# # Hand-synchronised sandwich block (LN, attention, LN, residual, LN, gated ternary FFN, LN, residual) in Bass with split float32r matmuls and a cross-block software pipeline

A Trainium2 kernel in raw Bass, reviewed for correctness before it was run.

## The reference

~~~python
import numpy as np
import jax
import jax.numpy as jnp
def _softmax(x, axis=-1):
    return jax.nn.softmax(x, axis=axis)
def _gelu(x):
    return jax.nn.gelu(x, approximate=True)
def _silu(x):
    return jax.nn.silu(x)
def _sigmoid(x):
    return jax.nn.sigmoid(x)
def _layernorm(x, axis=-1, eps=1e-05):
    m = jnp.mean(x, axis=axis, keepdims=True)
    v = jnp.var(x, axis=axis, keepdims=True)
    return (x - m) / jnp.sqrt(v + eps)
def _scatter_add(tgt, idx, src, axis=0):
    return tgt.at[idx].add(src)
def _segment_sum(src, seg, n):
    return jax.ops.segment_sum(src, seg, n)
kernel_name = 'mk_sandwich_d1_jaxref_r8_614a85'
def setup_inputs(seed: int=0):
    np.random.seed(seed)
    _w = jnp.asarray
    def _L0_attn_setup():
        import jax, jax.numpy as jnp
        import numpy as np
        DIM = 128
        key = jax.random.key(seed)
        kx, kw = jax.random.split(key)
        x = jax.random.normal(kx, (4, 256, DIM), dtype=jnp.float32)
        W_qkv = jax.random.normal(kw, (3 * DIM, DIM), dtype=jnp.float32) * DIM ** (-0.5)
        return {'x': x, 'W_qkv': W_qkv}
    _L0_attn_in = _L0_attn_setup()
    def _L0_ffn_setup():
        import jax, jax.numpy as jnp
        import numpy as np
        D_IN, D_HID = (128, 512)
        def _ternary(key, shape):
            return jax.random.randint(key, shape, -1, 2).astype(jnp.float32)
        def _tlin(x, w, s):
            return jnp.einsum('bsi,oi->bso', x, w) * s
        key = jax.random.key(seed)
        ks = jax.random.split(key, 12)
        inv = lambda fan: 1.0 / np.sqrt(fan).astype(np.float32)
        return {'x': jax.random.normal(ks[0], (4, 256, D_IN), dtype=jnp.float32), 'w1_w': _ternary(ks[1], (D_HID, D_IN)), 'w1_s': jax.random.uniform(ks[2], (D_HID,), dtype=jnp.float32) * inv(D_IN), 'w2_w': _ternary(ks[3], (D_HID, D_IN)), 'w2_s': jax.random.uniform(ks[4], (D_HID,), dtype=jnp.float32) * inv(D_IN), 'h1_w': _ternary(ks[5], (D_HID, D_HID)), 'h1_s': jax.random.uniform(ks[6], (D_HID,), dtype=jnp.float32) * inv(D_HID), 'h2_w': _ternary(ks[7], (D_HID, D_HID)), 'h2_s': jax.random.uniform(ks[8], (D_HID,), dtype=jnp.float32) * inv(D_HID), 'w3_w': _ternary(ks[9], (D_IN, D_HID)), 'w3_s': jax.random.uniform(ks[10], (D_IN,), dtype=jnp.float32) * inv(D_HID)}
    _L0_ffn_in = _L0_ffn_setup()
    _d = {'L0_attn_x': _L0_attn_in['x'], 'L0_attn_W_qkv': _L0_attn_in['W_qkv'], 'L0_ffn_w1_w': _L0_ffn_in['w1_w'], 'L0_ffn_w1_s': _L0_ffn_in['w1_s'], 'L0_ffn_w2_w': _L0_ffn_in['w2_w'], 'L0_ffn_w2_s': _L0_ffn_in['w2_s'], 'L0_ffn_h1_w': _L0_ffn_in['h1_w'], 'L0_ffn_h1_s': _L0_ffn_in['h1_s'], 'L0_ffn_h2_w': _L0_ffn_in['h2_w'], 'L0_ffn_h2_s': _L0_ffn_in['h2_s'], 'L0_ffn_w3_w': _L0_ffn_in['w3_w'], 'L0_ffn_w3_s': _L0_ffn_in['w3_s']}
    _x0 = _d['L0_attn_x']
    _d['L0_attn_x'] = jax.random.normal(jax.random.fold_in(jax.random.key(seed), 1), (8, 256, 128), dtype=_x0.dtype)
    del _x0
    return _d
def reference(L0_attn_x, L0_attn_W_qkv, L0_ffn_w1_w, L0_ffn_w1_s, L0_ffn_w2_w, L0_ffn_w2_s, L0_ffn_h1_w, L0_ffn_h1_s, L0_ffn_h2_w, L0_ffn_h2_s, L0_ffn_w3_w, L0_ffn_w3_s):
    def _L0_attn_ref(x, W_qkv):
        import jax, jax.numpy as jnp
        import numpy as np
        DIM = 128
        qkv = jnp.einsum('bnd,ed->bne', x, W_qkv)
        B, N, _ = qkv.shape
        qkv = qkv.reshape(B, N, 3, DIM).transpose(2, 0, 1, 3)
        q, k, v = (qkv[0], qkv[1], qkv[2])
        scale = DIM ** (-0.5)
        attn = jnp.einsum('bnd,bmd->bnm', q * scale, k)
        attn = jax.nn.softmax(attn, axis=-1)
        out = jnp.einsum('bnm,bmd->bnd', attn, v)
        return out
    def _L0_ffn_ref(x, w1_w, w1_s, w2_w, w2_s, h1_w, h1_s, h2_w, h2_s, w3_w, w3_s):
        import jax, jax.numpy as jnp
        import numpy as np
        D_IN, D_HID = (128, 512)
        def _ternary(key, shape):
            return jax.random.randint(key, shape, -1, 2).astype(jnp.float32)
        def _tlin(x, w, s):
            return jnp.einsum('bsi,oi->bso', x, w) * s
        h = jax.nn.silu(_tlin(x, w1_w, w1_s)) * _tlin(x, w2_w, w2_s)
        h = jax.nn.gelu(_tlin(h, h1_w, h1_s), approximate=False)
        h = jax.nn.gelu(_tlin(h, h2_w, h2_s), approximate=False)
        return _tlin(h, w3_w, w3_s)
    x = L0_attn_x
    x = x + _layernorm(_L0_attn_ref(_layernorm(x, axis=-1), L0_attn_W_qkv), axis=-1)
    x = x + _layernorm(_L0_ffn_ref(_layernorm(x, axis=-1), L0_ffn_w1_w, L0_ffn_w1_s, L0_ffn_w2_w, L0_ffn_w2_s, L0_ffn_h1_w, L0_ffn_h1_s, L0_ffn_h2_w, L0_ffn_h2_s, L0_ffn_w3_w, L0_ffn_w3_s), axis=-1)
    return x
_drawn_inputs = setup_inputs
def setup_inputs(seed=0):
    import zlib
    import numpy as np
    out = dict(_drawn_inputs(seed))
    spreads = {}
    factors = {}
    for name, (base, spread) in spreads.items():
        noise = np.random.default_rng([zlib.crc32(name.encode()), seed]).standard_normal(out[name].shape)
        drawn = base * np.exp(spread * noise) if base else spread * noise
        out[name] = jnp.asarray(drawn.astype(out[name].dtype))
    for name, factor in factors.items():
        out[name] = (out[name] * factor).astype(out[name].dtype)
    return out
~~~

## The kernel

A first version; none has passed the check yet.

The kernel runs the whole layer on chip for 2048 tokens, in four blocks of two batches, with each engine's program written out and ordered by about eighty semaphores. Every large matmul uses float32r operands split into a high and a low part, and three partial products recover near-fp32 accuracy. Wq and Wk are folded into one 128x128 matrix, and the softmax division is folded into the following layernorm through `eps_s2`. The front half of blocks b+1 and b+2 is interleaved with the FFN of block b, so that four F banks and four A banks cover all of PSUM.

~~~python
from contextlib import ExitStack
import numpy as np
import concourse.bass as bass
from concourse import mybir
P = 128
BATCHES, SEQ, D = 8, 256, 128
HID = 512
TILES = BATCHES * SEQ // P
TB = 4
TOK = TB * P
BLOCKS = TILES // TB
KT = HID // P
EPS = 1e-5
SCALE = float(D) ** -0.5
S_W1, S_W2, S_H1, S_H2, S_W3 = 0, KT, 2 * KT, 3 * KT, 4 * KT
N_SCALES = 4 * KT + 1
def sandwich_kernel(nc, x, w_attn, w12, h1, h2, w3, scales, out):
    f32, f32r = mybir.dt.float32, mybir.dt.float32r
    ACT, ALU = mybir.ActivationFunctionType, mybir.AluOpType
    AX = mybir.AxisListType.X
    x_view = x.rearrange("g (p j) d -> p g (j d)", j=2)
    out_view = out.rearrange("g (p j) d -> p g (j d)", j=2)
    ctx = ExitStack()
    with ctx:
        def sb(name, shape, dt=f32):
            return ctx.enter_context(nc.sbuf_tensor(name, shape, dt))
        def bank(name):
            return ctx.enter_context(nc.psum_tensor(name, [P, 512], f32))
        def sem(name):
            return ctx.enter_context(nc.semaphore(name))
        wa_raw = sb("wa_raw", [P, 3 * D])
        w12_raw = sb("w12_raw", [P, 2 * HID])
        h1_raw, h2_raw = sb("h1_raw", [P, KT, HID]), sb("h2_raw", [P, KT, HID])
        w3_raw = sb("w3_raw", [P, KT * D])
        sc = sb("sc", [P, N_SCALES])
        qk = sb("qk", [P, D])
        qk_hi, qk_lo = sb("qk_hi", [P, D], f32r), sb("qk_lo", [P, D], f32r)
        wv_hi, wv_lo = sb("wv_hi", [P, D], f32r), sb("wv_lo", [P, D], f32r)
        w12_hi, w12_lo = sb("w12_hi", [P, 2 * HID], f32r), sb("w12_lo", [P, 2 * HID], f32r)
        h1_hi, h1_lo = sb("h1_hi", [P, KT, HID], f32r), sb("h1_lo", [P, KT, HID], f32r)
        h2_hi, h2_lo = sb("h2_hi", [P, KT, HID], f32r), sb("h2_lo", [P, KT, HID], f32r)
        w3_hi, w3_lo = sb("w3_hi", [P, KT * D], f32r), sb("w3_lo", [P, KT * D], f32r)
        ident = sb("ident", [P, P])
        minus_half = sb("minus_half", [P, TB])
        xs = sb("xs", [P, TILES, D])
        x1 = sb("x1", [P, TILES, D])
        outs = sb("outs", [P, TILES, D])
        xn = sb("xn", [P, TB, D])
        xn2 = sb("xn2", [P, TB, D])
        probs = sb("probs", [P, TB, SEQ])
        y_n = sb("y_n", [P, TB, D])
        v_hi, v_lo = sb("v_hi", [P, TB, D], f32r), sb("v_lo", [P, TB, D], f32r)
        stats = sb("stats", [P, 4, TB, 6])
        mv = sb("mv", [P, 4, TB, 2])
        ve = sb("ve", [P, 4, TB])
        rstd = sb("rstd", [P, 4, TB])
        neg_max = sb("neg_max", [P, TB])
        sums = sb("sums", [P, TB])
        eps_s2 = sb("eps_s2", [P, TB])
        o_shift = sb("o_shift", [P, TILES])
        y_shift = sb("y_shift", [P, TB])
        LN_X, LN_O, LN_X1, LN_Y = range(4)
        xT_hi, xT_lo = sb("xT_hi", [P, TOK], f32r), sb("xT_lo", [P, TOK], f32r)
        gT_hi, gT_lo = sb("gT_hi", [P, TOK], f32r), sb("gT_lo", [P, TOK], f32r)
        pT_hi, pT_lo = sb("pT_hi", [P, 2, TOK], f32r), sb("pT_lo", [P, 2, TOK], f32r)
        x2T_hi, x2T_lo = sb("x2T_hi", [P, TOK], f32r), sb("x2T_lo", [P, TOK], f32r)
        silu1 = sb("silu1", [P, 2, TOK])
        act_full = sb("act_full", [P, 4, TOK])
        a1_hi, a1_lo = sb("a1_hi", [P, KT, TOK], f32r), sb("a1_lo", [P, KT, TOK], f32r)
        a2_hi, a2_lo = sb("a2_hi", [P, KT, TOK], f32r), sb("a2_lo", [P, KT, TOK], f32r)
        a3_hi, a3_lo = sb("a3_hi", [P, KT, TOK], f32r), sb("a3_lo", [P, KT, TOK], f32r)
        yT = sb("yT", [P, TOK])
        F = [bank(f"F{i}") for i in range(4)]
        A = [bank(f"A{i}") for i in range(4)]
        x_loaded = [sem(f"x_loaded{b}") for b in range(BLOCKS)]
        wa_loaded, w12_loaded, sc_loaded = sem("wa_loaded"), sem("w12_loaded"), sem("sc_loaded")
        h1_loaded, h2_loaded, w3_loaded = sem("h1_loaded"), sem("h2_loaded"), sem("w3_loaded")
        zeroed, ident_ready = sem("zeroed"), sem("ident_ready")
        qk_summed, qk_copied, qk_split, qk_ready = sem("qk_summed"), sem("qk_copied"), sem("qk_split"), sem("qk_ready")
        wv_split, wv_ready = sem("wv_split"), sem("wv_ready")
        w12_split, w12_ready = sem("w12_split"), sem("w12_ready")
        h1_split, h1_ready = sem("h1_split"), sem("h1_ready")
        h2_split, h2_ready = sem("h2_split"), sem("h2_ready")
        w3_split, w3_ready = sem("w3_split"), sem("w3_ready")
        chain = sem("vector_chain")
        var_ready = [sem(f"var_ready{i}") for i in range(4)]
        rstd_ready = [sem(f"rstd_ready{i}") for i in range(4)]
        xn_ready, xT_in_psum, xT_hi_ready, xT_ready = sem("xn_ready"), sem("xT_in_psum"), sem("xT_hi_ready"), sem("xT_ready")
        gT_in_psum, gT_hi_ready, gT_ready = sem("gT_in_psum"), sem("gT_hi_ready"), sem("gT_ready")
        v_in_psum, v_hi_ready, v_ready = sem("v_in_psum"), sem("v_hi_ready"), sem("v_ready")
        scores_ready, max_ready, probs_ready, sums_ready = sem("scores_ready"), sem("max_ready"), sem("probs_ready"), sem("sums_ready")
        pT_in_psum, pT_hi_ready, pT_ready = sem("pT_in_psum"), sem("pT_hi_ready"), sem("pT_ready")
        o_in_psum, x1_ready, xn2_ready = sem("o_in_psum"), sem("x1_ready"), sem("xn2_ready")
        x2T_in_psum, x2T_hi_ready, x2T_ready = sem("x2T_in_psum"), sem("x2T_hi_ready"), sem("x2T_ready")
        up_in_psum, silu_ready, a1_full, a1_hi_ready, a1_ready = sem("up_in_psum"), sem("silu_ready"), sem("a1_full"), sem("a1_hi_ready"), sem("a1_ready")
        h1_in_psum, a2_full, a2_hi_ready, a2_ready = sem("h1_in_psum"), sem("a2_full"), sem("a2_hi_ready"), sem("a2_ready")
        h2_in_psum, a3_full, a3_hi_ready, a3_ready = sem("h2_in_psum"), sem("a3_full"), sem("a3_hi_ready"), sem("a3_ready")
        yT_in_psum, yT_ready, y_in_psum = sem("yT_in_psum"), sem("yT_ready"), sem("y_in_psum")
        y_shift_ready, yn_ready, out_ready, out_stored = sem("y_shift_ready"), sem("yn_ready"), sem("out_ready"), sem("out_stored")
        block = ctx.enter_context(nc.Block())
        @block.sync
        def _(sp):
            def load_x(b):
                sp.dma_start(xs[:, TB * b:TB * (b + 1), :].rearrange("p (g j) d -> p g (j d)", j=2),
                             x_view[:, 2 * b:2 * b + 2, :]).then_inc(x_loaded[b], 16)
            load_x(0)
            sp.dma_start(wa_raw[:, :], w_attn).then_inc(wa_loaded, 16)
            load_x(1)
            sp.dma_start(w12_raw[:, :], w12).then_inc(w12_loaded, 16)
            sp.dma_start(sc[:, :], scales).then_inc(sc_loaded, 16)
            sp.dma_start(h1_raw[:, :, :], h1.rearrange("(k p) o -> p k o", p=P)).then_inc(h1_loaded, 16)
            load_x(2)
            sp.dma_start(h2_raw[:, :, :], h2.rearrange("(k p) o -> p k o", p=P)).then_inc(h2_loaded, 16)
            load_x(3)
            sp.dma_start(w3_raw[:, :], w3).then_inc(w3_loaded, 16)
            for b in range(BLOCKS):
                sp.wait_ge(out_ready, b + 1)
                sp.dma_start(out_view[:, 2 * b:2 * b + 2, :],
                             outs[:, TB * b:TB * (b + 1), :].rearrange("p (g j) d -> p g (j d)", j=2)).then_inc(out_stored, 16)
            sp.wait_ge(out_stored, 16 * BLOCKS)
        @block.gpsimd
        def _(pool):
            nc.gpsimd.memset(ident[:, :], 0.0).then_inc(zeroed, 1)
            nc.gpsimd.memset(minus_half[:, :], -0.5).then_inc(zeroed, 1)
            pool.wait_ge(zeroed, 2)
            nc.gpsimd.affine_select(out=ident[:, :], in_=ident[:, :], compare_op=ALU.not_equal, fill=1.0, base=0,
                                    pattern=[[-1, P]], channel_multiplier=1).then_inc(ident_ready, 1)
            def rsqrt(ln, b):
                pool.wait_ge(var_ready[ln], b + 1)
                nc.gpsimd.tensor_tensor(rstd[:, ln, :], ve[:, ln, :], minus_half[:, :], ALU.pow).then_inc(rstd_ready[ln], 1)
            def split_weights(raw, hi, loaded, split):
                pool.wait_ge(loaded, 16)
                nc.gpsimd.tensor_copy(hi, raw).then_inc(split, 1)
            def hi_part(b, o, full, dst, full_sem, hi_sem, used_sem, uses):
                if b > 0 and o == 0:
                    pool.wait_ge(used_sem, uses * b)
                pool.wait_ge(full_sem, KT * b + o + 1)
                nc.gpsimd.tensor_copy(dst[:, o, :], full).then_inc(hi_sem, 1)
            def last_add(b):
                pool.wait_ge(yn_ready, TB * (b + 1))
                pool.wait_ge(x1_ready, b + 1)
                nc.gpsimd.tensor_tensor(outs[:, TB * b:TB * (b + 1), :], y_n[:, :, :],
                                        x1[:, TB * b:TB * (b + 1), :], ALU.add).then_inc(out_ready, 1)
            rsqrt(LN_X, 0)
            rsqrt(LN_X, 1)
            for k in range(KT):
                split_weights(h1_raw[:, k, :], h1_hi[:, k, :], h1_loaded, h1_split)
            rsqrt(LN_O, 0)
            rsqrt(LN_X1, 0)
            for k in range(KT):
                split_weights(h2_raw[:, k, :], h2_hi[:, k, :], h2_loaded, h2_split)
            split_weights(w3_raw[:, :], w3_hi[:, :], w3_loaded, w3_split)
            for o in range(KT):
                hi_part(0, o, act_full[:, o, :], a1_hi, a1_full, a1_hi_ready, h1_in_psum, KT)
            for b in range(BLOCKS):
                for o in range(2):
                    hi_part(b, o, act_full[:, o, :], a2_hi, a2_full, a2_hi_ready, h2_in_psum, KT)
                if b + 1 < BLOCKS:
                    rsqrt(LN_O, b + 1)
                    rsqrt(LN_X1, b + 1)
                for o in range(2, KT):
                    hi_part(b, o, act_full[:, o, :], a2_hi, a2_full, a2_hi_ready, h2_in_psum, KT)
                if b + 2 < BLOCKS:
                    rsqrt(LN_X, b + 2)
                for o in range(KT):
                    hi_part(b, o, act_full[:, o, :], a3_hi, a3_full, a3_hi_ready, yT_in_psum, 1)
                if b + 1 < BLOCKS:
                    for o in range(KT):
                        hi_part(b + 1, o, act_full[:, o, :], a1_hi, a1_full, a1_hi_ready, h1_in_psum, KT)
                rsqrt(LN_Y, b)
                last_add(b)
        @block.scalar
        def _(act):
            def hi_from_psum(dst, src, ready, n, done):
                act.wait_ge(ready, n)
                nc.scalar.activation(dst, src, ACT.Copy).then_inc(done, 1)
            def exps(b):
                for t in range(TB):
                    g, j = divmod(t, 2)
                    if j == 0:
                        act.wait_ge(max_ready, 2 * b + g + 1)
                    if b > 0 and t == 0:
                        act.wait_ge(pT_in_psum, 2 * b)
                        act.wait_ge(x1_ready, b)
                    nc.scalar.activation(probs[:, t, :], S_BANK[g][:, j * SEQ:(j + 1) * SEQ], ACT.Exp,
                                         bias=neg_max[:, t:t + 1], accum_out=sums[:, t:t + 1]).then_inc(probs_ready, 1)
            def front(b, part):
                if part == 0:
                    if b > 0:
                        act.wait_ge(scores_ready, 2 * b)
                    hi_from_psum(xT_hi[:, :], A[0][:, :], xT_in_psum, b + 1, xT_hi_ready)
                else:
                    hi_from_psum(gT_hi[:, :], A[1][:, :], gT_in_psum, b + 1, gT_hi_ready)
                    if b > 0:
                        act.wait_ge(o_in_psum, b)
                    hi_from_psum(v_hi[:, :, :], A[2][:, :], v_in_psum, b + 1, v_hi_ready)
            def probs_hi(b):
                for g in range(2):
                    if b > 0 and g == 0:
                        act.wait_ge(o_in_psum, b)
                    hi_from_psum(pT_hi[:, g, :], PT_BANK[g][:, :], pT_in_psum, 2 * b + g + 1, pT_hi_ready)
            def x2T(b):
                if b > 0:
                    act.wait_ge(up_in_psum, KT * b)
                hi_from_psum(x2T_hi[:, :], A[3][:, :], x2T_in_psum, b + 1, x2T_hi_ready)
            def silus(b):
                for o in range(KT):
                    act.wait_ge(up_in_psum, KT * b + o + 1)
                    if KT * b + o >= 2:
                        act.wait_ge(a1_full, KT * b + o - 1)
                    nc.scalar.activation(silu1[:, o % 2, :], F[2 * (o % 2)][:, :], ACT.Silu,
                                         scale=sc[:, S_W1 + o:S_W1 + o + 1]).then_inc(silu_ready, 1)
            def gelu(b, o, first_scale, in_psum, slot_free, done):
                act.wait_ge(in_psum, KT * b + o + 1)
                act.wait_ge(slot_free, KT * b + o + 1)
                nc.scalar.activation(act_full[:, o, :], F[o][:, :], ACT.Gelu,
                                     scale=sc[:, first_scale + o:first_scale + o + 1]).then_inc(done, 1)
            def finish(b):
                act.wait_ge(yT_in_psum, b + 1)
                if b > 0:
                    act.wait_ge(y_in_psum, b)
                nc.scalar.activation(yT[:, :], A[1][:, :], ACT.Copy, scale=sc[:, S_W3:S_W3 + 1]).then_inc(yT_ready, 1)
                act.wait_ge(y_shift_ready, b + 1)
                if b > 0:
                    act.wait_ge(out_ready, b)
                for t in range(TB):
                    nc.scalar.activation(y_n[:, t, :], A[2][:, t * D:(t + 1) * D], ACT.Identity,
                                         bias=y_shift[:, t:t + 1], scale=rstd[:, LN_Y, t:t + 1]).then_inc(yn_ready, 1)
            S_BANK = (A[3], A[0])
            PT_BANK = (A[3], A[1])
            act.wait_ge(qk_summed, 1)
            nc.scalar.activation(qk[:, :], F[0][:, 0:D], ACT.Copy, scale=SCALE).then_inc(qk_copied, 1)
            act.wait_ge(w12_loaded, 16)
            nc.scalar.activation(w12_hi[:, :], w12_raw[:, :], ACT.Copy).then_inc(w12_split, 1)
            act.wait_ge(sc_loaded, 16)
            front(0, 0)
            front(0, 1)
            exps(0)
            probs_hi(0)
            x2T(0)
            front(1, 0)
            front(1, 1)
            silus(0)
            for b in range(BLOCKS):
                if b + 1 < BLOCKS:
                    exps(b + 1)
                    probs_hi(b + 1)
                for o in range(KT):
                    gelu(b, o, S_H1, h1_in_psum, a1_ready, a2_full)
                if b + 1 < BLOCKS:
                    x2T(b + 1)
                gelu(b, 0, S_H2, h2_in_psum, a2_ready, a3_full)
                if b + 2 < BLOCKS:
                    front(b + 2, 0)
                gelu(b, 1, S_H2, h2_in_psum, a2_ready, a3_full)
                if b + 2 < BLOCKS:
                    front(b + 2, 1)
                gelu(b, 2, S_H2, h2_in_psum, a2_ready, a3_full)
                gelu(b, 3, S_H2, h2_in_psum, a2_ready, a3_full)
                if b + 1 < BLOCKS:
                    silus(b + 1)
                finish(b)
        @block.vector
        def _(dve):
            links = [0]
            def link(ins):
                links[0] += 1
                ins.then_inc(chain, 1)
                dve.wait_ge(chain, links[0])
            def lo_part(dst, full, hi, hi_sem, n, done):
                dve.wait_ge(hi_sem, n)
                nc.vector.tensor_tensor(dst, full, hi.bitcast(f32), ALU.subtract).then_inc(done, 1)
            def statistics(ln, tiles):
                for t in range(TB):
                    last = nc.vector.bn_stats(stats[:, ln, t, :], tiles(t))
                link(last)
                for t in range(TB):
                    last = nc.vector.bn_aggr(mv[:, ln, t, :], stats[:, ln, t, :])
                link(last)
            def x_norm(b):
                if b > 0:
                    dve.wait_ge(xT_in_psum, b)
                dve.wait_ge(x_loaded[b], 16)
                statistics(LN_X, lambda t: xs[:, TB * b + t, :])
                nc.vector.tensor_scalar(ve[:, LN_X, :], mv[:, LN_X, :, 1], EPS, None, ALU.add).then_inc(var_ready[LN_X], 1)
                normalise(b, LN_X, lambda t: xs[:, TB * b + t, :], xn, xn_ready)
            def normalise(b, ln, src, dst, done):
                dve.wait_ge(rstd_ready[ln], b + 1)
                for t in range(TB):
                    nc.vector.tensor_scalar(dst[:, t, :], src(t), mv[:, ln, t, 0:1], rstd[:, ln, t:t + 1],
                                            ALU.subtract, ALU.mult).then_inc(done, 1)
            def maxima(b):
                for g, s in enumerate((A[3], A[0])):
                    dve.wait_ge(scores_ready, 2 * b + g + 1)
                    if b > 0 and g == 0:
                        dve.wait_ge(probs_ready, TB * b)
                    nc.vector.tensor_reduce(neg_max[:, 2 * g:2 * g + 2], s[:, :].rearrange("p (j m) -> p j m", j=2),
                                            AX, ALU.max, negate=True).then_inc(max_ready, 1)
            def xT_part(b):
                lo_part(xT_lo[:, :], A[0][:, :], xT_hi[:, :], xT_hi_ready, b + 1, xT_ready)
            def gv_part(b):
                lo_part(gT_lo[:, :], A[1][:, :], gT_hi[:, :], gT_hi_ready, b + 1, gT_ready)
                lo_part(v_lo[:, :, :], A[2][:, :].rearrange("p (t d) -> p t d", t=TB), v_hi[:, :, :], v_hi_ready, b + 1, v_ready)
            def probs_lo(b):
                dve.wait_ge(probs_ready, TB * (b + 1))
                nc.vector.scalar_tensor_tensor(eps_s2[:, :], sums[:, :], EPS, sums[:, :], ALU.mult, ALU.mult).then_inc(sums_ready, 1)
                for g, s in enumerate((A[3], A[1])):
                    lo_part(pT_lo[:, g, :], s[:, :], pT_hi[:, g, :], pT_hi_ready, 2 * b + g + 1, pT_ready)
            def attention_out(b):
                dve.wait_ge(o_in_psum, b + 1)
                o = lambda t: A[2][:, t * D:(t + 1) * D]
                statistics(LN_O, o)
                dve.wait_ge(sums_ready, b + 1)
                nc.vector.tensor_tensor(ve[:, LN_O, :], mv[:, LN_O, :, 1], eps_s2[:, :], ALU.add).then_inc(var_ready[LN_O], 1)
                dve.wait_ge(rstd_ready[LN_O], b + 1)
                for t in range(TB):
                    last = nc.vector.scalar_tensor_tensor(x1[:, TB * b + t, :], o(t), rstd[:, LN_O, t:t + 1], xs[:, TB * b + t, :],
                                                          ALU.mult, ALU.add)
                last.then_inc(x1_ready, 1)
                nc.vector.tensor_tensor(o_shift[:, TB * b:TB * (b + 1)], mv[:, LN_O, :, 0], rstd[:, LN_O, :], ALU.mult)
                dve.wait_ge(x1_ready, b + 1)
                x1t = lambda t: x1[:, TB * b + t, :]
                statistics(LN_X1, x1t)
                nc.vector.tensor_scalar(ve[:, LN_X1, :], mv[:, LN_X1, :, 1], EPS, None, ALU.add).then_inc(var_ready[LN_X1], 1)
                if b > 0:
                    dve.wait_ge(x2T_in_psum, b)
                normalise(b, LN_X1, x1t, xn2, xn2_ready)
            def x2T_part(b):
                lo_part(x2T_lo[:, :], A[3][:, :], x2T_hi[:, :], x2T_hi_ready, b + 1, x2T_ready)
            def gated(b, o):
                dve.wait_ge(silu_ready, KT * b + o + 1)
                if b > 0:
                    dve.wait_ge(a3_ready, KT * (b - 1) + o + 1)
                nc.vector.scalar_tensor_tensor(act_full[:, o, :], F[2 * (o % 2) + 1][:, :], sc[:, S_W2 + o:S_W2 + o + 1],
                                               silu1[:, o % 2, :], ALU.mult, ALU.mult).then_inc(a1_full, 1)
            def act_lo(b, o, dst, hi, hi_sem, done):
                lo_part(dst[:, o, :], act_full[:, o, :], hi[:, o, :], hi_sem, KT * b + o + 1, done)
            def gates(b):
                gated(b, 0)
                for o in range(1, KT):
                    gated(b, o)
                    act_lo(b, o - 1, a1_lo, a1_hi, a1_hi_ready, a1_ready)
                act_lo(b, KT - 1, a1_lo, a1_hi, a1_hi_ready, a1_ready)
            def y_norm(b):
                dve.wait_ge(y_in_psum, b + 1)
                if b > 0:
                    dve.wait_ge(yn_ready, TB * b)
                statistics(LN_Y, lambda t: A[2][:, t * D:(t + 1) * D])
                nc.vector.tensor_scalar(ve[:, LN_Y, :], mv[:, LN_Y, :, 1], EPS, None, ALU.add).then_inc(var_ready[LN_Y], 1)
                dve.wait_ge(rstd_ready[LN_Y], b + 1)
                link(nc.vector.tensor_tensor(y_shift[:, :], mv[:, LN_Y, :, 0], rstd[:, LN_Y, :], ALU.mult))
                nc.vector.scalar_tensor_tensor(y_shift[:, :], y_shift[:, :], -1.0, o_shift[:, TB * b:TB * (b + 1)],
                                               ALU.mult, ALU.subtract).then_inc(y_shift_ready, 1)
            def weights_lo(dst, raw, hi, split, n, done):
                lo_part(dst, raw, hi, split, n, done)
            dve.wait_ge(wa_loaded, 16)
            nc.vector.tensor_copy(wv_hi[:, :], wa_raw[:, 2 * D:3 * D]).then_inc(wv_split, 1)
            lo_part(wv_lo[:, :], wa_raw[:, 2 * D:3 * D], wv_hi[:, :], wv_split, 1, wv_ready)
            x_norm(0)
            dve.wait_ge(qk_copied, 1)
            nc.vector.tensor_copy(qk_hi[:, :], qk[:, :]).then_inc(qk_split, 1)
            lo_part(qk_lo[:, :], qk[:, :], qk_hi[:, :], qk_split, 1, qk_ready)
            xT_part(0)
            gv_part(0)
            maxima(0)
            x_norm(1)
            lo_part(w12_lo[:, :], w12_raw[:, :], w12_hi[:, :], w12_split, 1, w12_ready)
            probs_lo(0)
            for k in range(KT):
                lo_part(h1_lo[:, k, :], h1_raw[:, k, :], h1_hi[:, k, :], h1_split, k + 1, h1_ready)
            attention_out(0)
            x2T_part(0)
            xT_part(1)
            gv_part(1)
            maxima(1)
            gates(0)
            for k in range(KT):
                lo_part(h2_lo[:, k, :], h2_raw[:, k, :], h2_hi[:, k, :], h2_split, k + 1, h2_ready)
            lo_part(w3_lo[:, :], w3_raw[:, :], w3_hi[:, :], w3_split, 1, w3_ready)
            for b in range(BLOCKS):
                if b + 1 < BLOCKS:
                    probs_lo(b + 1)
                act_lo(b, 0, a2_lo, a2_hi, a2_hi_ready, a2_ready)
                act_lo(b, 1, a2_lo, a2_hi, a2_hi_ready, a2_ready)
                if b + 1 < BLOCKS:
                    attention_out(b + 1)
                act_lo(b, 2, a2_lo, a2_hi, a2_hi_ready, a2_ready)
                act_lo(b, 3, a2_lo, a2_hi, a2_hi_ready, a2_ready)
                if b + 1 < BLOCKS:
                    x2T_part(b + 1)
                if b + 2 < BLOCKS:
                    x_norm(b + 2)
                act_lo(b, 0, a3_lo, a3_hi, a3_hi_ready, a3_ready)
                if b + 2 < BLOCKS:
                    xT_part(b + 2)
                act_lo(b, 1, a3_lo, a3_hi, a3_hi_ready, a3_ready)
                if b + 2 < BLOCKS:
                    gv_part(b + 2)
                act_lo(b, 2, a3_lo, a3_hi, a3_hi_ready, a3_ready)
                if b + 2 < BLOCKS:
                    maxima(b + 2)
                act_lo(b, 3, a3_lo, a3_hi, a3_hi_ready, a3_ready)
                if b + 1 < BLOCKS:
                    gates(b + 1)
                y_norm(b)
        @block.tensor
        def _(pe):
            def product(out, terms):
                last = None
                for n, (w_hi, w_lo, x_hi, x_lo) in enumerate(terms):
                    for m, (w, v) in enumerate(((w_hi, x_hi), (w_hi, x_lo), (w_lo, x_hi))):
                        last = nc.tensor.matmul(out, w, v, start=(n == 0 and m == 0), stop=(n == len(terms) - 1 and m == 2))
                return last
            def front_transposes(b):
                pe.wait_ge(xn_ready, TB * (b + 1))
                if b > 0:
                    pe.wait_ge(probs_ready, TB * b)
                for t in range(TB):
                    last = nc.tensor.transpose(A[0][:, t * P:(t + 1) * P], xn[:, t, :], ident[:, :])
                last.then_inc(xT_in_psum, 1)
            def front_projections(b):
                pe.wait_ge(xT_ready, b + 1)
                if b > 0:
                    pe.wait_ge(pT_ready, 2 * b)
                else:
                    pe.wait_ge(qk_ready, 1)
                    pe.wait_ge(wv_ready, 1)
                product(A[1][:, :], [(qk_hi[:, :], qk_lo[:, :], xT_hi[:, :], xT_lo[:, :])]).then_inc(gT_in_psum, 1)
                if b > 0:
                    pe.wait_ge(x1_ready, b)
                for t in range(TB):
                    c = slice(t * P, (t + 1) * P)
                    last = product(A[2][:, c], [(xT_hi[:, c], xT_lo[:, c], wv_hi[:, :], wv_lo[:, :])])
                last.then_inc(v_in_psum, 1)
            def front_scores(b):
                pe.wait_ge(gT_ready, b + 1)
                if b > 0:
                    pe.wait_ge(x2T_ready, b)
                for g, s in enumerate((A[3], A[0])):
                    keys = slice(g * SEQ, (g + 1) * SEQ)
                    for j in range(2):
                        c = slice((2 * g + j) * P, (2 * g + j + 1) * P)
                        last = product(s[:, j * SEQ:(j + 1) * SEQ], [(gT_hi[:, c], gT_lo[:, c], xT_hi[:, keys], xT_lo[:, keys])])
                    last.then_inc(scores_ready, 1)
            def probs_transposes(b):
                for g, s in enumerate((A[3], A[1])):
                    pe.wait_ge(probs_ready, TB * b + 2 * g + 2)
                    if g == 0:
                        pe.wait_ge(ident_ready, 1)
                    elif b >= 2:
                        pe.wait_ge(yT_ready, b - 1)
                    elif b == 0:
                        pe.wait_ge(gT_ready, 1)
                    for h in range(2):
                        for j in range(2):
                            c = (2 * h + j) * P
                            last = nc.tensor.transpose(s[:, c:c + P], probs[:, 2 * g + j, h * P:(h + 1) * P], ident[:, :])
                    last.then_inc(pT_in_psum, 1)
            def attend(b):
                pe.wait_ge(v_ready, b + 1)
                if b >= 2:
                    pe.wait_ge(yn_ready, TB * (b - 1))
                for t in range(TB):
                    g, j = divmod(t, 2)
                    if j == 0:
                        pe.wait_ge(pT_ready, 2 * b + g + 1)
                    last = product(A[2][:, t * D:(t + 1) * D],
                                   [(pT_hi[:, g, (2 * h + j) * P:(2 * h + j + 1) * P], pT_lo[:, g, (2 * h + j) * P:(2 * h + j + 1) * P],
                                     v_hi[:, 2 * g + h, :], v_lo[:, 2 * g + h, :]) for h in range(2)])
                last.then_inc(o_in_psum, 1)
            def x2_transposes(b):
                pe.wait_ge(pT_ready, 2 * b + 1)
                pe.wait_ge(xn2_ready, TB * (b + 1))
                for t in range(TB):
                    last = nc.tensor.transpose(A[3][:, t * P:(t + 1) * P], xn2[:, t, :], ident[:, :])
                last.then_inc(x2T_in_psum, 1)
            def up(b):
                pe.wait_ge(x2T_ready, b + 1)
                if b == 0:
                    pe.wait_ge(w12_ready, 1)
                for o in range(KT):
                    if o >= 2:
                        pe.wait_ge(a1_full, KT * b + o - 1)
                    elif b > 0:
                        pe.wait_ge(a3_full, KT * (b - 1) + 2 * o + 2)
                    for m in range(2):
                        c = slice(m * HID + o * P, m * HID + (o + 1) * P)
                        last = product(F[2 * (o % 2) + m][:, :], [(w12_hi[:, c], w12_lo[:, c], x2T_hi[:, :], x2T_lo[:, :])])
                    last.then_inc(up_in_psum, 1)
            def hidden(b, o, w_hi, w_lo, x_hi, x_lo, x_sem, w_sem, bank_sem, bank_n, done):
                if b == 0 and o == 0:
                    pe.wait_ge(w_sem, KT)
                pe.wait_ge(bank_sem, bank_n)
                if o == 0:
                    pe.wait_ge(x_sem, KT * (b + 1))
                c = slice(o * P, (o + 1) * P)
                product(F[o][:, :], [(w_hi[:, k, c], w_lo[:, k, c], x_hi[:, k, :], x_lo[:, k, :]) for k in range(KT)]).then_inc(done, 1)
            def down(b):
                pe.wait_ge(a3_ready, KT * (b + 1))
                if b == 0:
                    pe.wait_ge(w3_ready, 1)
                pe.wait_ge(gT_ready, min(b + 3, BLOCKS))
                product(A[1][:, :], [(w3_hi[:, k * D:(k + 1) * D], w3_lo[:, k * D:(k + 1) * D], a3_hi[:, k, :], a3_lo[:, k, :])
                                     for k in range(KT)]).then_inc(yT_in_psum, 1)
            def y_transposes(b):
                pe.wait_ge(yT_ready, b + 1)
                pe.wait_ge(v_ready, min(b + 3, BLOCKS))
                for t in range(TB):
                    last = nc.tensor.transpose(A[2][:, t * P:(t + 1) * P], yT[:, t * P:(t + 1) * P], ident[:, :])
                last.then_inc(y_in_psum, 1)
            def h1_layer(b, o):
                hidden(b, o, h1_hi, h1_lo, a1_hi, a1_lo, a1_ready, h1_ready, a1_full, KT * b + 3 + o // 2, h1_in_psum)
            def h2_layer(b, o):
                hidden(b, o, h2_hi, h2_lo, a2_hi, a2_lo, a2_ready, h2_ready, a2_full, KT * b + o + 1, h2_in_psum)
            pe.wait_ge(wa_loaded, 16)
            nc.tensor.matmul(F[0][:, 0:D], wa_raw[:, 0:D], wa_raw[:, D:2 * D], start=True, stop=True).then_inc(qk_summed, 1)
            pe.wait_ge(ident_ready, 1)
            front_transposes(0)
            front_projections(0)
            front_scores(0)
            probs_transposes(0)
            attend(0)
            x2_transposes(0)
            front_transposes(1)
            front_projections(1)
            front_scores(1)
            pe.wait_ge(qk_copied, 1)
            up(0)
            for b in range(BLOCKS):
                h1_layer(b, 0)
                if b + 1 < BLOCKS:
                    probs_transposes(b + 1)
                h1_layer(b, 1)
                if b + 1 < BLOCKS:
                    attend(b + 1)
                h1_layer(b, 2)
                h1_layer(b, 3)
                if b + 1 < BLOCKS:
                    x2_transposes(b + 1)
                h2_layer(b, 0)
                if b + 2 < BLOCKS:
                    front_transposes(b + 2)
                h2_layer(b, 1)
                if b + 2 < BLOCKS:
                    front_projections(b + 2)
                h2_layer(b, 2)
                if b + 2 < BLOCKS:
                    front_scores(b + 2)
                h2_layer(b, 3)
                if b + 1 < BLOCKS:
                    up(b + 1)
                down(b)
                y_transposes(b)
def kernel(**inputs):
    import concourse.bacc as bacc
    from concourse.bass_utils import run_bass_kernel_spmd
    a = {name: np.asarray(value) for name, value in inputs.items()}
    w_qkv = a["L0_attn_W_qkv"]
    arrays = {
        "x": a["L0_attn_x"],
        "w_attn": np.concatenate([w_qkv[:D], w_qkv[D:2 * D], w_qkv[2 * D:].T], axis=1),
        "w12": np.concatenate([a["L0_ffn_w1_w"].T, a["L0_ffn_w2_w"].T], axis=1),
        "h1": a["L0_ffn_h1_w"].T,
        "h2": a["L0_ffn_h2_w"].T,
        "w3": a["L0_ffn_w3_w"].T.reshape(KT, P, D).transpose(1, 0, 2).reshape(P, KT * D),
        "scales": np.concatenate([a["L0_ffn_" + n].reshape(-1, P) for n in ("w1_s", "w2_s", "h1_s", "h2_s", "w3_s")]).T,
    }
    arrays = {name: np.ascontiguousarray(value) for name, value in arrays.items()}
    nc = bacc.Bacc("TRN2", target_bir_lowering=False, num_devices=1)
    args = [nc.dram_tensor(name, v.shape, mybir.dt.from_np(v.dtype), kind="ExternalInput").ap() for name, v in arrays.items()]
    out = nc.dram_tensor("out", (BATCHES, SEQ, D), mybir.dt.float32, kind="ExternalOutput").ap()
    sandwich_kernel(nc, *args, out)
    result = run_bass_kernel_spmd(nc, [arrays], core_ids=[0])
    return result.results[0]["out"]
~~~

## The check

The check is the build for the chip, then a run in the instruction-level simulator with its race detector on. The run must end, and the outputs must be finite and agree with the reference within bounds. The ways it can end:

A. it passes
B. a data race: two accesses to the same memory (SBUF, PSUM or DRAM) that nothing orders, a PSUM bank conflict among them
C. a semaphore race: a wait that different increments can meet, or an increment or clear that is not ordered with a wait and can change what the wait sees
D. deadlock or hang: instructions wait on each other for ever, whether the build finds the cycle, the simulator stops, or the run times out
E. NaN or inf turns up in an output or on the way
F. wrong values: finite, but they differ from the reference by more than the check allows
G. a read of memory that was never written or still holds another tile's data, or an access out of bounds
H. the build refuses the kernel: no space, an operand or instruction that the hardware rules do not allow, or a check of the builder such as low-precision accumulation
I. the chip stops the program with an error

## The review, before the run

**Space.** The SBUF tensors add up to 195,924 bytes per partition, below the roughly 208 KiB usable. PSUM holds eight one-bank tensors, exactly full. There are 78 semaphores.

**A banks, in PE order.**
- A1 runs gT0, PT0, gT1, PT1, gT2, yT0, PT2, gT3, yT1, PT3, yT2, yT3. PT1 has no wait of its own for g=1, but `front_scores(1)` already waited `gT_ready` >= 2. yT2 follows `attend(3)`, which waited `pT_ready` >= 8. yT3 follows `y_transposes(2)`, which waited `yT_ready` >= 3.
- A2 runs v0, o0, v1, o1, v2, y0, o2, v3, y1, o3, y2, y3. `x1_ready`, `v_ready` and `yn_ready` cover most steps. y2 is covered by `xn2_ready` >= 16 in `x2_transposes(3)`. y3 is covered by `yT_ready` >= 4, because ACT writes yT(3) after its y_n(2) reads.
- A3 (scores, PT, x2T) is guarded by `probs_ready` 4b+2, `pT_ready` 2b+1 and `x2T_ready` b.
- A0 (xT, scores) is guarded by `xT_ready` and `probs_ready` 4b.

**F banks.** `up` with o<2 waits `a3_full` 4(b-1)+2 or +4, which frees F0/F1 or F2/F3. `h1_layer` waits `a1_full` 4b+3 or 4b+4. `h2_layer` waits `a2_full` 4b+o+1. All match the last reader.

**Bank collisions.** The Trainium skill's PSUM page says two engines on one bank and quadrant collide even when both only read. ACT always takes the high part first and DVE waits for its semaphore. `exps` waits `max_ready`. Silu reads F0/F2 while `gated` reads F1/F3. PE signals only after the last column slice of a bank.

**Accumulation flags.** Each `product` opens with start and closes before the next group in its bank starts, so clearing the bits loses no open sum.

**Same-engine hazards on DVE.** The skill's VectorE page says program order alone does not make a read-after-write safe. `link` separates bn_stats, bn_aggr and their consumers. `x1_ready`, `sums_ready`, `wv_split` and `qk_split` cover others, and `a1_hi_ready`, through Pool's wait for `a1_full`, covers the read of `act_full` after `gated`. `o_shift` has no increment, but later `link` waits precede its read in `y_norm`.

**SBUF reuse.**
- `act_full[o]` passes from gated to gelu H1 to gelu H2 to gated through `a1_ready`, `a2_ready` and `a3_ready`; each implies that Pool's copy is finished.
- The a1/a2/a3 high parts wait on `h1_in_psum`, `h2_in_psum` and `yT_in_psum`.
- `probs`, `sums`, `neg_max`, `y_n`, `y_shift` and `rstd` each have a wait on the previous reader.

**Semaphores.** Each compute semaphore has one incrementing engine. `out_stored` counts four DMAs but is waited on only at the full 64.

**Deadlock.** In trip b Pool runs a2 high 0–1, LN_O, LN_X1, a2 high 2–3, LN_X(b+2), a3 high, a1 high(b+1), LN_Y, add. DVE requests these in that order. ACT and PE interleave consistently: `front(b+2, 0)` follows H2 gelu 0, as the transposes follow `h2_layer(b, 0)`. No cycle appears, and the last two trips drop the same pieces on every engine.

**Layout and numerics.** Token order 2p+j is the same on load and store. The key half h matches v tile 2g+h. Leaving the mean out of x1 is harmless to LN_X1, and `y_shift` restores it. Adding eps·s² to the unnormalised variance is exact algebra. Biased variance and erf Gelu match the reference.

**Least trusted.** `hi_from_psum(v_hi[:, :, :], A[2][:, :], ...)` pairs a [128,4,128] output with a [128,512] input. `gv_part` rearranges the same bank first. The element counts and order agree, so it fails only if the builder demands equal shapes. `ALU.pow` in a Pool tensor_tensor, Pool writes of float32r and `ACT.Copy` with a pointer scale are smaller build risks.

Chances: A 70, B 6, C 2, D 3, E 2, F 5, G 1, H 10, I 1.

Forecast: A

## The result

The version passed the check.

## Why

The only run is the pass. No earlier try and no run with a part left out is shown, so each slip named here is reasoned from the code and not run.

**Up-projection banks.** `up` writes F0/F1 for even o and F2/F3 for odd o. For o >= 2, `pe.wait_ge(a1_full, KT * b + o - 1)` makes PE wait for the gate that last read the pair. With b = 0 and o = 2 the value is 1, which is `gated(0, 0)`. That gate itself waited for `silu_ready`, so both readers are finished. One less would be a wait for 0, and PE could overwrite F0/F1 while ACT or DVE reads them.

For o < 2 and b > 0 the wait is `pe.wait_ge(a3_full, KT * (b - 1) + 2 * o + 2)`. At b = 1 this gives 2 for F0/F1 and 4 for F2/F3, the H2 gelus that empty those banks. With 2 in both places, `up(1)` could enter F2/F3 before gelus 2 and 3 had read them.

**Shared A banks.** Each split takes the high part on ACT first. `lo_part` then opens with `dve.wait_ge(hi_sem, n)`, so the two engines never read the bank together. Likewise `act.wait_ge(max_ready, 2 * b + g + 1)` keeps Exp behind the maximum. Without it, ACT and DVE could read one bank at once, and Exp could read `neg_max` before it was written.

**Orders carried by other waits.** The tail of A2 has no wait on its last reader's own semaphore. At b = 2, `v_ready` stays at 4 and says nothing about o3. `x2_transposes(3)` has already waited for `xn2_ready` >= 16, which follows every DVE read of o3. At b = 3, `yT_ready` >= 4 follows ACT's y_n(2) reads in ACT's own program.

Some explicit waits repeat such an order. `pe.wait_ge(yT_ready, b - 1)` at b = 2 is one. The Exps of block 2 come after `finish(0)` on ACT, and PE waits for those Exps anyway. Leaving it out alone should change nothing.

**Same-engine reads on DVE.** `link` waits between bn_stats, bn_aggr and the variance step. `dve.wait_ge(x1_ready, b + 1)` stands between the writes of x1 and their statistics. Without that wait no semaphore would order the two, though four other DVE instructions stand between each tile's write and its bn_stats; whether the race detector would then object is not shown.

**act_full.** The three uses per slot are chained by `a1_ready`, `a2_ready` and `a3_ready`. Each comes from a `lo_part` that already waited for Pool's copy, so one semaphore covers both readers.

**Algebra.** x1 omits the mean of the attention output. LN_X1 removes any per-row constant, and `y_shift` subtracts `o_shift` at the end. The term EPS·sums² puts epsilon on the scale of the undivided softmax. A plain EPS in LN_O would weight it wrongly by the square of the softmax sum.

**Not settled.** The pass shows that the build took the `v_hi` operands of unlike shape, `ALU.pow` on Pool and the pointer scale on `ACT.Copy`. It does not show the margin to the bounds, or whether all three partial products are needed.

## On a chip

A simulator pass leaves open how the chip behaves under many completion increments from several engines at once; the VectorE page of the Trainium skill tells of a trn2 bug in which high-rate increments from one engine can deadlock another, and in this kernel every compute instruction of ACT and Pool and most of those of DVE increment a semaphore. Nothing shown measures what the float32r rounding or the Silu and Gelu tables add to the error for this kernel.

## The review in hindsight

The forecast was right. The deciding step was listing the users of A1 and A2 in PE order and asking of each reuse what had finished. That closed the places where the `v_ready` wait in `y_transposes` proves nothing about the last reader: "y2 is covered by `xn2_ready` >= 16 in `x2_transposes(3)`" and "y3 is covered by `yT_ready` >= 4". A reader looking only for a wait on the last reader's semaphore could have called these races.

The F-bank counts were also stated with values, and the byte total and the 78 semaphores agree with a recount.

Its least trusted place, the `v_hi` copy with unlike shapes, was a fair doubt. Nothing printed says whether the builder compares shapes or only element counts, and the pass answers it for this call.

One part is thin. Under numerics it checks the algebra but gives no error estimate for the three-product split, so its 5 for F rested on no number. It also did not say that some of the waits it lists are implied by others, so they are not all equally load-bearing.

## What to carry to other kernels

In a hand-synchronised pipeline, write for each PSUM bank the full list of its users in the order of the writing engine, first and last trips included, and name for each reuse the wait or waits that prove every earlier reader finished. That wait may sit in an earlier call or follow from another engine's program order, so a missing local wait is not yet a race. Check separately that two engines reading one bank are ordered, and that a read on VectorE of what VectorE has just written has a semaphore wait or an explicit drain between.
